# A change to a kernel

A Trainium2 kernel in Tile. Each change is traced through the code before it is run; then its result is given, and at the end why.

## The reference

~~~python
import numpy as np
import jax
import jax.numpy as jnp
def _softmax(x, axis=-1):
    return jax.nn.softmax(x, axis=axis)
def _gelu(x):
    return jax.nn.gelu(x, approximate=True)
def _silu(x):
    return jax.nn.silu(x)
def _sigmoid(x):
    return jax.nn.sigmoid(x)
def _layernorm(x, axis=-1, eps=1e-05):
    m = jnp.mean(x, axis=axis, keepdims=True)
    v = jnp.var(x, axis=axis, keepdims=True)
    return (x - m) / jnp.sqrt(v + eps)
def _scatter_add(tgt, idx, src, axis=0):
    return tgt.at[idx].add(src)
def _segment_sum(src, seg, n):
    return jax.ops.segment_sum(src, seg, n)
kernel_name = 'mk_gnn_preln_d2_gnn_r8_7d0ddf'
def setup_inputs(seed: int=0):
    np.random.seed(seed)
    _w = jnp.asarray
    def _rec_inputs():
        import jax
        import jax.numpy as jnp
        _gk = jax.random.key(seed)
        x = -0.0003019 + 1 * jax.random.normal(jax.random.fold_in(_gk, 1), (1250, 1024), jnp.float32)
        _s = jax.random.randint(jax.random.fold_in(_gk, 2), (20000,), 0, 1250, jnp.int32)
        _d = jax.random.randint(jax.random.fold_in(_gk, 3), (20000,), 0, 1250, jnp.int32)
        _loop = jnp.arange(1250, dtype=jnp.int32)
        src = jnp.concatenate([_s, _d, _loop])
        dst = jnp.concatenate([_d, _s, _loop])
        _o = jnp.argsort(dst, stable=True)
        src = src[_o]
        dst = dst[_o]
        edge_type_2 = jax.random.randint(jax.random.fold_in(_gk, 13), (41250,), 0, 2, jnp.int32)
        return (x, src, dst, edge_type_2)
    x, src, dst, edge_type_2 = _rec_inputs()
    def _L0_gnn_setup():
        import jax, jax.numpy as jnp
        import numpy as np
        D_MODEL = 1024
        D_FF = 286
        NUM_REL = 2
        EPS = 1e-06
        def t5_layer_norm(x, weight):
            var = jnp.mean(jnp.square(x.astype(jnp.float32)), axis=-1, keepdims=True)
            return weight * (x * jax.lax.rsqrt(var + EPS))
        def rgcn_conv(x, edge_index, edge_type, W_rel, W_root, bias):
            N = x.shape[0]
            src, dst = (edge_index[0], edge_index[1])
            h_src = x[src]
            out = x @ W_root + bias
            for r in range(NUM_REL):
                w = (edge_type == r).astype(x.dtype)
                msg = h_src @ W_rel[r] * w[:, None]
                sums = jax.ops.segment_sum(msg, dst, num_segments=N)
                cnt = jax.ops.segment_sum(w, dst, num_segments=N)
                out = out + sums / jnp.maximum(cnt, 1.0)[:, None]
            return out
        key = jax.random.key(seed)
        ks = jax.random.split(key, 8)
        N, E = (2500, 40000)
        hidden_states = jax.random.normal(ks[0], (N, D_MODEL), dtype=jnp.float32)
        edge_index = jax.random.randint(ks[1], (2, E), 0, N, dtype=jnp.int64)
        edge_type = jax.random.randint(ks[2], (E,), 0, NUM_REL, dtype=jnp.int64)
        ln_weight = jnp.ones((D_MODEL,), dtype=jnp.float32)
        W_rel = jax.random.normal(ks[3], (NUM_REL, D_MODEL, D_FF), dtype=jnp.float32) * (1.0 / np.sqrt(D_MODEL))
        W_root = jax.random.normal(ks[4], (D_MODEL, D_FF), dtype=jnp.float32) * (1.0 / np.sqrt(D_MODEL))
        conv_bias = jnp.zeros((D_FF,), dtype=jnp.float32)
        wo_weight = jax.random.normal(ks[5], (D_FF, D_MODEL), dtype=jnp.float32) * (1.0 / np.sqrt(D_FF))
        return {'hidden_states': hidden_states, 'edge_index': edge_index, 'edge_type': edge_type, 'ln_weight': ln_weight, 'W_rel': W_rel, 'W_root': W_root, 'conv_bias': conv_bias, 'wo_weight': wo_weight}
    _L0_gnn_all = _L0_gnn_setup()
    _L0_gnn_in = {k: v for k, v in _L0_gnn_all.items() if k in ('ln_weight', 'W_rel', 'W_root', 'conv_bias', 'wo_weight')}
    del _L0_gnn_all
    def _L1_gnn_setup():
        import jax, jax.numpy as jnp
        import numpy as np
        NEG_SLOPE = 0.1
        EPS = 1e-05
        key = jax.random.key(seed)
        k1, k2, k3, k4, k5 = jax.random.split(key, 5)
        N, E, DIN, DOUT = (1250, 20000, 1024, 1024)
        x = jax.random.normal(k1, (N, DIN), dtype=jnp.float32)
        W = jax.random.normal(k2, (DIN, DOUT), dtype=jnp.float32) * 0.02
        a = jax.random.normal(k3, (1, 2 * DOUT), dtype=jnp.float32) * 0.02
        src = jax.random.randint(k4, (E,), 0, N, dtype=jnp.int64)
        dst = jax.random.randint(k5, (E,), 0, N, dtype=jnp.int64)
        return {'x': x, 'W': W, 'a': a, 'src': src, 'dst': dst}
    _L1_gnn_all = _L1_gnn_setup()
    _L1_gnn_in = {k: v for k, v in _L1_gnn_all.items() if k in ('W', 'a')}
    del _L1_gnn_all
    return {'x': x, 'src': src, 'dst': dst, 'edge_type_2': edge_type_2, 'L0_gnn_ln_weight': _L0_gnn_in['ln_weight'], 'L0_gnn_W_rel': _L0_gnn_in['W_rel'], 'L0_gnn_W_root': _L0_gnn_in['W_root'], 'L0_gnn_conv_bias': _L0_gnn_in['conv_bias'], 'L0_gnn_wo_weight': _L0_gnn_in['wo_weight'], 'L1_gnn_W': _L1_gnn_in['W'], 'L1_gnn_a': _L1_gnn_in['a']}
def reference(x, src, dst, edge_type_2, L0_gnn_ln_weight, L0_gnn_W_rel, L0_gnn_W_root, L0_gnn_conv_bias, L0_gnn_wo_weight, L1_gnn_W, L1_gnn_a):
    import jax
    import jax.numpy as jnp
    def _L0_gnn_ref(hidden_states, edge_index, edge_type, ln_weight, W_rel, W_root, conv_bias, wo_weight):
        import jax, jax.numpy as jnp
        import numpy as np
        D_MODEL = 1024
        D_FF = 286
        NUM_REL = 2
        EPS = 1e-06
        def t5_layer_norm(x, weight):
            var = jnp.mean(jnp.square(x.astype(jnp.float32)), axis=-1, keepdims=True)
            return weight * (x * jax.lax.rsqrt(var + EPS))
        def rgcn_conv(x, edge_index, edge_type, W_rel, W_root, bias):
            N = x.shape[0]
            src, dst = (edge_index[0], edge_index[1])
            h_src = x[src]
            out = x @ W_root + bias
            for r in range(NUM_REL):
                w = (edge_type == r).astype(x.dtype)
                msg = h_src @ W_rel[r] * w[:, None]
                sums = jax.ops.segment_sum(msg, dst, num_segments=N)
                cnt = jax.ops.segment_sum(w, dst, num_segments=N)
                out = out + sums / jnp.maximum(cnt, 1.0)[:, None]
            return out
        norm_x = t5_layer_norm(hidden_states, ln_weight)
        y = jax.nn.elu(rgcn_conv(norm_x, edge_index, edge_type, W_rel, W_root, conv_bias))
        y = y @ wo_weight
        return hidden_states + y
    def _L1_gnn_ref(x, W, a, src, dst):
        import jax, jax.numpy as jnp
        import numpy as np
        NEG_SLOPE = 0.1
        EPS = 1e-05
        N = x.shape[0]
        d = W.shape[1]
        h = x @ W
        a_l, a_r = (a[0, :d], a[0, d:])
        al = h @ a_l
        ar = h @ a_r
        e = jnp.exp(-jax.nn.leaky_relu(al[src] + ar[dst], negative_slope=NEG_SLOPE))
        rowsum = jax.ops.segment_sum(e, src, num_segments=N)
        h_prime = jax.ops.segment_sum(e[:, None] * h[dst], src, num_segments=N)
        h_prime = h_prime / (rowsum[:, None] + EPS)
        return jax.nn.elu(h_prime)
    edge_index = jnp.stack([src, dst])
    h = jnp.maximum(_layernorm(x, axis=-1), 0.0)
    x = x + _L0_gnn_ref(h, edge_index, edge_type_2, L0_gnn_ln_weight, L0_gnn_W_rel, L0_gnn_W_root, L0_gnn_conv_bias, L0_gnn_wo_weight)
    h = jnp.maximum(_layernorm(x, axis=-1), 0.0)
    x = x + _L1_gnn_ref(h, L1_gnn_W, L1_gnn_a, src, dst)
    return x
_drawn_inputs = setup_inputs
def setup_inputs(seed=0):
    import zlib
    import numpy as np
    out = dict(_drawn_inputs(seed))
    spreads = {'L0_gnn_ln_weight': (1.0, 0.2), 'L0_gnn_conv_bias': (0.0, 0.1)}
    factors = {'L1_gnn_a': 8.0}
    for name, (base, spread) in spreads.items():
        noise = np.random.default_rng([zlib.crc32(name.encode()), seed]).standard_normal(out[name].shape)
        drawn = base * np.exp(spread * noise) if base else spread * noise
        out[name] = jnp.asarray(drawn.astype(out[name].dtype))
    for name, factor in factors.items():
        out[name] = (out[name] * factor).astype(out[name].dtype)
    return out
~~~

## The kernel

This version passes the check below. Parts that the changes do not touch are left out, as marked.

~~~python
from contextlib import ExitStack
import concourse.bass as bass
import concourse.tile as tile
from concourse import mybir
from concourse.masks import make_identity
from concourse._compat import with_exitstack
F32 = mybir.dt.float32
F16 = mybir.dt.float16
BF16 = mybir.dt.bfloat16
I32 = mybir.dt.int32
U16 = mybir.dt.uint16
AF = mybir.ActivationFunctionType
ALU = mybir.AluOpType
AX = mybir.AxisListType
PSUM = bass.MemoryType.PSUM
def _bcast_rows(ap, n_part, width, offset=0):
    return bass.AP(tensor=ap.tensor, offset=ap.offset + offset, ap=[[0, n_part], [1, width]])
F32R = mybir.dt.float32r
N = 1250
T = 10
ROWS = [min(128, N - t * 128) for t in range(T)]
PE_ = 125
J = 3
GE = J * PE_
NG = 110
W = 16
NPAD = 1280
def general_arm(tc, out_ctx, x, src, dst, etype, ln_w, w_rel, w_root, conv_bias, wo, w_gat, a_gat, out,
                ident, ones, eps5, eps6, const, wt, xs_full, cnt_raw):
    nc = tc.nc
    ctx = out_ctx
    N, D = x.shape
    E = src.shape[0]
    F = w_root.shape[1]
    P = 125
    T = N // P
    NCH = E // P
    QP = 110
    J = NCH // QP
    U = 8
    KD = D // 128
# ... lines 42 to 45 left out
    xs = [t_[:P] for t_ in xs_full]
    cnt = cnt_raw.bitcast(U16)[:P, :T * 2 * N].rearrange("p (t r n) -> p t r n", t=T, r=2)
    lnw = const.tile([128, KD], F32, name="lnw_g")
    bias = const.tile([P, F], F32, name="bias_g")
    wpool_ctx = ExitStack()
    wo_p = wpool_ctx.enter_context(tc.tile_pool(name="wo_p", bufs=1, side="right"))
    wcat = [w[:, :3 * F] for w in wt]
    wo_sb = wo_p.tile([128, 3, D], F32, name="wo_g")
    with ExitStack() as ec:
        ep = ec.enter_context(tc.tile_pool(name="ep", bufs=1))
# ... lines 56 to 76 left out
        meta = ep.tile([P, NCH + U, 2], F32, name="meta")
# ... lines 78 to 81 left out
        keys = ep.tile([P, T, 2, 128], F16, name="keys")
        nc.gpsimd.iota(keys, pattern=[[P, T], [N, 2], [1, 128]], base=-N, channel_multiplier=0,
                       allow_small_or_imprecise_dtypes=True)
# ... lines 85 to 92 left out
        lo = ep.tile([QP, J], F32, name="lo")
        nc.vector.tensor_reduce(lo, dstf, AX.X, ALU.min)
        nc.vector.tensor_scalar_add(lo, lo, -float(P))
        hi = ep.tile([QP, J], F32, name="hi")
# ... lines 97 to 102 left out
        ends = ep.tile([QP, 2, T, J], F32, name="ends")
# ... lines 104 to 108 left out
        with tc.tile_pool(name="eps", bufs=2, space=PSUM) as eps:
# ... lines 110 to 161 left out
    yh = ctx.enter_context(tc.tile_pool(name="yh", bufs=1))
    ps = ctx.enter_context(tc.tile_pool(name="ps", bufs=2, space=PSUM))
    sm = ctx.enter_context(tc.tile_pool(name="sm", bufs=4))
    def small(name):
        return sm.tile([P, 1], F32, name=name)
# ... lines 167 to 178 left out
        nc.scalar.activation(h, xt, AF.Relu, bias=nmr, scale=rstd)
        return h
    def transposed(work, h, scale):
        hT = work.tile([128, KD, P], F32, name="hT")
        for g in range(KD // 4):
            pt = ps.tile([128, 4, 128], F32, name="tp", bufs=4)
# ... lines 185 to 201 left out
    with tc.tile_pool(name="work1", bufs=1) as work:
# ... lines 203 to 215 left out
        def products(t, kept):
            hT, rms = kept
            py = ps.tile([P, 2, 512], F32, name="mm")
# ... lines 219 to 234 left out
    with tc.tile_pool(name="work2", bufs=1) as work:
# ... lines 236 to 243 left out
                    pt = ps.tile([128, 4, 128], F32, name="tp", bufs=4)
# ... lines 245 to 250 left out
        def means(t, both):
            pm = ps.tile([P, 2, 512], F32, name="mm")
# ... lines 253 to 258 left out
            for r in range(2):
                inv = small("inv")
# ... lines 261 to 271 left out
            pt = ps.tile([128, 4, 128], F32, name="tp", bufs=4)
# ... lines 273 to 277 left out
            po = ps.tile([P, 2, 512], F32, name="mm")
# ... lines 279 to 285 left out
    hs = {}
    n_al = const.tile([P, T], F32, name="n_al")
    n_ar = const.tile([P, T], F32, name="n_ar")
    with tc.tile_pool(name="work3", bufs=1) as work:
        a_sb = work.tile([P, 2, D], F32, name="a_sb", bufs=1)
        nc.scalar.dma_start(a_sb.rearrange("p a d -> p (a d)"), _bcast_rows(a_gat, P, 2 * D))
        def product(t, hT):
            ph = ps.tile([P, 2, 512], F32, name="mm")
# ... lines 294 to 297 left out
            hg = yh.tile([P, D], F32, name=f"h{t}", tag=f"yh{t}")
# ... lines 299 to 306 left out
    with tc.tile_pool(name="work4", bufs=1) as work:
        rows = work.tile([P, T, P], F32, name="rows", bufs=1)
        for g0 in range(0, T, 4):
            n = min(4, T - g0)
            pt = ps.tile([128, 4, 128], F32, name="tp", bufs=4)
# ... lines 312 to 315 left out
        def weights(s, _):
            cols = slice(s * P, (s + 1) * P)
            c = work.tile([P, T, P], F32, name="c")
            nc.vector.tensor_tensor(c, cnt[:, :, 0, cols], cnt[:, :, 1, cols], ALU.add)
            z = work.tile([P, T, P], F32, name="z")
            nc.vector.tensor_tensor(z, rows[:, s:s + 1, :].to_broadcast([P, T, P]),
                                    n_ar[:, :, None].to_broadcast([P, T, P]), ALU.add)
            nc.vector.scalar_tensor_tensor(z, z, 0.1, z, op0=ALU.mult, op1=ALU.min)
            nc.vector.scalar_tensor_tensor(z, c, 1e30, z, op0=ALU.mult, op1=ALU.min)
            nc.scalar.activation(z, z, AF.Exp)
            nc.vector.tensor_mul(c, c, z)
            return c
        def sums(s, c):
            pp = ps.tile([P, 2, 512], F32, name="mm")
            prs = ps.tile([128, 4, 128], F32, name="tp", bufs=4)
            for t in range(T):
                st, sp = t == 0, t == T - 1
                nc.tensor.matmul(prs[:P, 0, 0:1], c[:, t, :], ones[:P], start=st, stop=sp)
                for n in range(2):
                    nc.tensor.matmul(pp[:, n, :], c[:, t, :], hs[t][:, n * 512:(n + 1) * 512],
                                     start=st, stop=sp)
            inv = small("inv")
            nc.vector.tensor_scalar_add(inv, prs[:P, 0, 0:1], 1e-5)
            nc.vector.reciprocal(inv, inv)
            hp = work.tile([P, D], F32, name="hp")
            nc.vector.tensor_scalar(hp, pp.rearrange("p a b -> p (a b)"), inv, None, op0=ALU.mult)
            ex = work.tile([P, D], F32, name="ex")
            nc.vector.tensor_scalar_min(ex, hp, 0.0)
            nc.scalar.activation(ex, ex, AF.Exp)
            nc.vector.scalar_tensor_tensor(ex, ex, -1.0, xs[s], op0=ALU.add, op1=ALU.add)
            nc.vector.scalar_tensor_tensor(ex, hp, 0.0, ex, op0=ALU.max, op1=ALU.add)
# ... lines 347 to 353 stand in the diff
    F = w_root.shape[1]
# ... lines 355 to 360 stand in the diff
    ps = ctx.enter_context(tc.tile_pool(name="ps", bufs=2, space=PSUM))
    sm = ctx.enter_context(tc.tile_pool(name="sm", bufs=4))
    def small(name):
        return sm.tile([128, 1], F32, name=name)
    def bank(name, dtype=F32):
        return ps.tile([128, 4, 128], dtype, name=name, tag="tp", bufs=3)
    def own_bank(name):
        return ps.tile([128, 4, 128], F32, name=name, tag="own", bufs=1)
    def norm_relu(work, xt, n):
# ... lines 370 to 373 left out
        nc.vector.bn_aggr(mv[:n], st[:n])
        rstd = small("rstd")
        nc.scalar.activation(rstd[:n], mv[:n, 1:2], AF.Sqrt, bias=eps5[:n], scale=1.0)
# ... lines 377 to 383 stand in the diff
        hT = work.tile([128, KD, 128], F32, name="hT", bufs=2)
        for g in range(KD // 4):
            pt = bank("tp")
            for i in range(4):
                k = 4 * g + i
                nc.tensor.transpose(pt[:, i, :n], h[:n, k * 128:(k + 1) * 128], ident[:n, :n])
            o = hT[:, 4 * g:4 * g + 4, :n]
            if (g + turn) % 2 == 0:
                nc.scalar.activation(o, pt[:, :, :n], AF.Copy)
            else:
                nc.vector.tensor_copy(o, pt[:, :, :n])
        return hT
# ... lines 396 to 402 stand in the diff
        idle = own_bank("idle")
        for _ in range(12):
            nc.tensor.matmul(idle[:, 0, :], ident, ident, start=True, stop=True)
        loads(0)
        nc.sync.dma_start(rows, edges)
        nc.sync.dma_start(firsts_at, _bcast_rows(firsts, 128, NG))
        loads(1)
        work = c1.enter_context(tc.tile_pool(name="work1", bufs=2))
        c1.enter_context(tc.manual_schedule(
            engines={mybir.EngineType.PE, mybir.EngineType.DVE, mybir.EngineType.Activation}))
        los = {}
        def low_hots(q):
            los[q // 2] = hot.tile([PE_, 128, 2 * J], BF16, name="lo", bufs=2)
# ... lines 416 to 479 left out
                hTs[t] = work.tile([128, KD, 128], F32, name="hT", bufs=2), []
# ... lines 481 to 485 left out
        def scaled(t, g):
            n, (hT, pts) = ROWS[t], hTs[t]
            for i in range(4):
                k = 4 * g + i
                nc.scalar.activation(hT[:, k, :n], pts[g][:, i, :n], AF.Copy, scale=lnw[:, k:k + 1])
        def residual(t):
            n = ROWS[t]
            nc.gpsimd.dma_start(xs[t][:n], hs_.pop(t)[:n], accum_op=ALU.add)
        def first_part(t):
# ... lines 495 to 501 stand in the diff
                y0[:n].rearrange("p (a b) -> p a b", a=2), py[:n, :, F:F + HF], rms[:n],
                bias[:n].rearrange("p (a b) -> p a b", a=2), op0=ALU.mult, op1=ALU.add,
            )
            nc.scalar.activation(yb[:n, 0, :, :F], py[:n, :, :F], AF.Copy, scale=rms[:n])
            nc.gpsimd.memset(yb[:n, 0, :, F:F + 1], 1.0)
        def second_part(t):
            n, py, yb, rms = ROWS[t], pys.pop(t), ybs[t], rmss.pop(t)
            rest = work.tile([128, D], F32, name="rest", tag="rest", bufs=1)[:, :2 * F].rearrange("p (r f) -> p r f", r=2)
# ... lines 510 to 513 left out
        def third_part(t):
            n, rest, yb = ROWS[t], rests_.pop(t), ybs[t]
# ... lines 516 to 526 left out
        nc.vector.scalar_tensor_tensor(keys, block, float(W), d, op0=ALU.mult, op1=ALU.add)
# ... lines 528 to 589 left out
            pys[t] = ps.tile([128, 2, 512], F32, name="mm")
# ... lines 591 to 608 left out
                done = max(done, want)
        for part in (first_part, second_part, third_part):
            part(T - 1)
    wg = wt
# ... lines 613 to 625 stand in the diff
    os2 = [meta[:, 288 * i:288 * i + F] for i in range(2)]
    a_of = [turned("a").rearrange("p k n -> p (k n)") for _ in range(2)]
    def load_weights(k):
        nc.sync.dma_start(w2[k][:, :, :H], w_gat[k * 128:(k + 1) * 128, :].rearrange("p (h c) -> p h c", h=2))
# ... lines 630 to 633 left out
    for (f0, f1), w in zip(FB, wo_of):
        nc.sync.dma_start(w, wo[f0:f1, :])
    for i in range(4):
        nc.sync.dma_start(rest_w[32 * i:32 * i + FR], wo[256:F, :])
    for k in range(2, KD):
# ... lines 639 to 645 stand in the diff
        nc.vector.tensor_tensor(wo4[64:], rest_w[64:], high_w[64:], ALU.subtract)
    def score_column(k, i):
        nc.vector.scalar_tensor_tensor(spare.rearrange("p (h c) -> p h c", h=2), w2[k][:, :, :H], -1.0,
                                       a_of[i].rearrange("p (h c) -> p h c", h=2), op0=ALU.mult,
                                       op1=ALU.mult, accum_out=w2[k][:, i, H:])
    def means(t):
        n = ROWS[t]
        pm = ps.tile([128, 2, 512], F32, name="mm")
# ... lines 654 to 662 left out
        inv = sm.tile([128, 2], F32, name="inv2")
# ... lines 664 to 672 left out
    def elu(t, o):
# ... lines 674 to 679 left out
        high, low = r[:n, 0::2, :FR], r[:n, 1::2, :FR]
# ... lines 681 to 694 left out
    def way_back(t, turned_o):
        n = ROWS[t]
        oT, rT = turned_o
        po = ps.tile([128, 2, 512], F32, name="mm")
        for c in range(2):
            cs = slice(c * 512, (c + 1) * 512)
            for i in range(2):
                nc.tensor.matmul(po[:n, c, :], oT[:, i, :n], wo_of[i][:, cs], start=(i == 0), stop=False)
            nc.tensor.matmul(po[:n, c, :], rT[:, :n], wo4[:, cs], start=False, stop=True)
        return po
# ... lines 705 to 710 stand in the diff
    nc.vector.memset(score, 0.0)
    n_al, n_ar = score[:, 0, :], score[:, 1, :]
    rows = meta[:, D + 2:D + 2 + T * 128].rearrange("p (t n) -> p t n", t=T)
    def three(name):
# ... lines 715 to 728 stand in the diff
        for i, (c0, c1) in enumerate(CUTS):
            o = pp[:n, i, :c1 - c0] if i < 2 else p3[:n, :c1 - c0]
            for k in range(KD):
                nc.tensor.matmul(o, hT[:, k, :n], wg[k][:, c0:c1], start=(k == 0), stop=(k == KD - 1))
        new_h(t)
        hg = hs[t]
# ... lines 735 to 742 stand in the diff
    def weight_sums(k):
        nc.vector.tensor_tensor(t1s[k], w12[k], w11[k], ALU.subtract)
        nc.vector.tensor_tensor(t2s[k], w22[k], t1s[k], ALU.subtract)
        nc.vector.tensor_tensor(t4s[k], w21[k], t2s[k], ALU.subtract)
    def last_weight_sums():
        for k in range(KH):
# ... lines 749 to 762 left out
    def turn_second(i):
# ... lines 764 to 766 left out
        for g in range(2):
            pt = bank("tp")
            p["p2"].append(pt)
            for k in range(4):
                c = 4 * g + k
                nc.tensor.transpose(pt[:, k, :n], h[:n, c * 128:(c + 1) * 128], ident[:n, :n])
        p["s1"], p["s2"] = s12[:, 0], s12[:, 1]
        p["a2"] = turned("a2")
        nc.scalar.activation(p["a2"][:, 4:, :n], p["p2"][1][:, :, :n], AF.Copy)
        nc.vector.tensor_tensor(p["s1"][:, :, :n], p["p2"][0][:, :, :n], p["a2"][:, 4:, :n], ALU.add)
        nc.vector.tensor_tensor(p["s2"], p["s1"], p["a1"][:, :4, :], ALU.subtract)
# ... lines 778 to 784 stand in the diff
        c0, c1 = JS[j]
        for k in range(KH):
            nc.tensor.matmul(o[:a.shape[2], :c1 - c0], a[:, k, :], b[k][:, c0:c1], start=(start and k == 0),
                             stop=(k == KH - 1), skip_group_check=not start)
# ... lines 789 to 823 left out
    def p3(i, j):
# ... lines 825 to 827 left out
        nc.vector.tensor_tensor(o, o, u["z"][:, :u["m"]], ALU.add)
    def row(t):
        pt = bank("tp")
        nc.tensor.transpose(pt[:, 0, :], n_al[:, t:t + 1].to_broadcast([128, 128]), ident)
        nc.vector.tensor_copy(rows[:, t, :], pt[:, 0, :])
# ... lines 833 to 907 stand in the diff
    def turn(t):
        hTs[t] = transposed(work, hs_.pop(t), ROWS[t], 0)
    hs_ = {}
    columns = [(k, i) for k in range(KD) for i in range(2)]
    def some_columns(n):
        for _ in range(n):
            if columns:
                score_column(*columns.pop(0))
    with tc.manual_schedule(
            engines={mybir.EngineType.PE, mybir.EngineType.DVE, mybir.EngineType.Activation}):
# ... lines 918 to 934 left out
    norm(1)
    add_back(T - 2, way_back(T - 2, oTs.pop(T - 2)))
    oTs[T - 1] = turn_back(T - 1, os_.pop(T - 1))
# ... lines 938 to 943 stand in the diff
    add_back(T - 1, way_back(T - 1, oTs.pop(T - 1)))
# ... lines 945 to 956 stand in the diff
    p1(*order[0])
    for (i, j), after in zip(order, order[1:] + [None]):
        p2(i, j)
# ... lines 960 to 966 left out
        if after:
            p1(*after)
            if j == 1:
                turn_second(i + 1)
        p4(i, j)
        p3(i, j)
# ... lines 973 to 990 stand in the diff
    tc: tile.TileContext,
    x: bass.AP,
    src: bass.AP,
    dst: bass.AP,
    etype: bass.AP,
# ... lines 996 to 1007 left out
):
    nc = tc.nc
    D = x.shape[1]
    F = w_root.shape[1]
    KD = D // 128
# ... lines 1013 to 1021 stand in the diff
    def loads(part):
        if part == 0:
            for c in (slice(0, 512), slice(512, D)):
                nc.sync.dma_start(xs[0][:, c], x[:128, c])
        for k in range(1) if part == 0 else range(1, KD):
# ... lines 1027 to 1034 left out
    eps5 = const.tile([128, 1], F32, name="eps5")
    nc.vector.memset(eps5, 1e-5)
    eps6 = const.tile([128, 1], F32, name="eps6")
    nc.vector.memset(eps6, 1e-6)
    ones = const.tile([128, 1], F32, name="ones")
    lnw = const.tile([128, KD], F32, name="lnw")
    nc.scalar.dma_start(lnw, lnw_cols)
    nc.scalar.activation(ones, eps5, AF.Sqrt)
    bias = const.tile([128, F], F32, name="bias")
    ident = const.tile([128, 128], F32, name="ident")
    make_identity(nc, ident)
    n_odd = const.tile([1, 1], I32, name="n_odd")
    meta = const.tile([128, 2376], F32, name="meta")
    parts, at = [], 0
# ... lines 1049 to 1051 left out
    keys = parts[0].rearrange("p (q j) -> p q j", j=J)
    lows = parts[1].bitcast(F16).rearrange("p (q j) -> p q j", j=J)
    hot_ck = parts[2].bitcast(BF16).rearrange("p (q c) -> p q c", c=2 * T)
    iota_lo = parts[3].bitcast(F16).rearrange("p (l j) -> p l j", j=2 * J)
    nc.vector.memset(ones, 1.0)
    iota_key, iota_ck, ck = parts[4].bitcast(F16), parts[5].bitcast(F16), parts[6]
    firsts_at = meta[:, at - NG:at].bitcast(I32)
    nc.gpsimd.iota(iota_key, pattern=[[1, 2 * T * W]], base=0, channel_multiplier=0,
                   allow_small_or_imprecise_dtypes=True)
    nc.gpsimd.iota(iota_lo, pattern=[[1, 128], [0, 2 * J]], base=0, channel_multiplier=0,
                   allow_small_or_imprecise_dtypes=True)
    nc.gpsimd.iota(iota_ck, pattern=[[1, 2 * T]], base=1, channel_multiplier=0,
                   allow_small_or_imprecise_dtypes=True)
# ... lines 1065 to 1075 stand in the diff
        'L0_gnn_conv_bias', 'L0_gnn_wo_weight', 'L1_gnn_W', 'L1_gnn_a']
_OUTS = [((1250, 1024), 'float32')]
def _laid_out(inputs):
    import numpy as _np
# ... lines 1080 to 1087 left out
    }
def kernel(**inputs):
    import numpy as _np
    import concourse.bacc as _bacc
# ... lines 1092 to 1098 stand in the diff
    for name in inputs:
        a = _np.ascontiguousarray(inputs[name])
        arrays[f"in_{name}_dram"] = a
        args.append(nc.dram_tensor(f"in_{name}_dram", a.shape, _mybir.dt.from_np(a.dtype), kind="ExternalInput").ap())
    for i, (shape, dtype) in enumerate(_OUTS):
        dt = _mybir.dt.from_np(_np.dtype(dtype))
        args.append(nc.dram_tensor(f"out_{i}_dram", shape, dt, kind="ExternalOutput").ap())
# ... lines 1106 to 1110 left out
~~~

## The check

Each version is built for the chip and then run in the instruction-level simulator with its race detector on. The run must end, and the outputs must be finite and agree with the reference within bounds. A version can fail by a data race, a semaphore race, a deadlock, NaN or inf, wrong values, a read of memory that it has not written, or a refusal by the build. The simulator fills memory that was never written with NaN and refuses most reads of bytes that still belong to an earlier tile. Tile gives a tile its slot at its first write; tiles of one tag take their slots in the order in which the code first writes them, while other ready work may be reordered; a deadlock over slots is found when the kernel is built.

## Change 1, to the kernel above

~~~diff
--- before.py
+++ after.py
@@ -347,7 +347,7 @@
             nc.sync.dma_start(out[s * P:(s + 1) * P, :], ex)
         in_stages(weights, sums)
 def fast_arm(tc, ctx, edges, firsts, w_root, conv_bias, wo, w_gat, a_gat, out,
-             ident, eps5, eps6, lnw, const, wt, wcat, bias, xs, cnt_raw,
+             ident, eps5, eps6, lnw, const, big, wt, wcat, bias, xs, cnt_raw,
              meta, keys, lows, hot_ck, ck, firsts_at, n_odd, iota_lo, iota_key, iota_ck, loads):
     nc = tc.nc
     D = w_gat.shape[0]
@@ -355,6 +355,7 @@
     KD = D // 128
     HF = F // 2
     FB = [(0, 128), (128, 256)]
+    YW = T * 64 + D // 2 + 1
     cnt = cnt_raw.rearrange("p (h r n) -> p h r n", h=T, r=2)
     cnt_w = cnt_raw.rearrange("p (c n) -> p c n", n=NPAD)
     yh = ctx.enter_context(tc.tile_pool(name="yh", bufs=1))
@@ -377,7 +378,7 @@
         nc.vector.reciprocal(rstd[:n], rstd[:n])
         nmr = small("nmr")
         nc.vector.scalar_tensor_tensor(nmr[:n], mv[:n, 0:1], -1.0, rstd[:n], op0=ALU.mult, op1=ALU.mult)
-        h = work.tile([128, D], F32, name="h")
+        h = work.tile([128, T * 128], F32, name="h")[:, :D]
         nc.scalar.activation(h[:n], xt[:n], AF.Relu, bias=nmr[:n], scale=rstd[:n])
         return h
     def transposed(work, h, n, turn):
@@ -396,7 +397,7 @@
     y0s, ybs = {}, {}
     with ExitStack() as c1:
         hot = c1.enter_context(tc.tile_pool(name="hot", bufs=5))
-        room = [yh.tile([128, F + 3 * (F + 2)], F32, name=f"room{t}", tag=f"yh{t}") for t in (9, 8, 7)]
+        room = [yh.tile([128, YW], F32, name=f"room{t}", tag=f"yh{t}") for t in (9, 8, 7)]
         rows = room[0][:, :3 * NG * J].bitcast(I32).rearrange("p (i q j) -> p i q j", i=3, j=J)
         raw = rows[:PE_]
         first = firsts_at[:PE_]
@@ -495,7 +496,7 @@
             n, py = ROWS[t], pys[t]
             nc.vector.reciprocal(rmss[t][:n], rmss[t][:n])
             rms = rmss[t]
-            y = yh.tile([128, F + 3 * (F + 2)], F32, name=f"y{t}", tag=f"yh{t}")
+            y = yh.tile([128, YW], F32, name=f"y{t}", tag=f"yh{t}")
             y0, yb = y[:, :F], y[:, F:].bitcast(BF16).rearrange("p (s r f) -> p s r f", s=3, r=2)
             y0s[t], ybs[t] = y0, yb
             nc.vector.scalar_tensor_tensor(
@@ -613,13 +614,17 @@
     H = D // 2
     w2 = [w.rearrange("p (h c) -> p h c", h=2) for w in wg]
     work = ctx.enter_context(tc.tile_pool(name="work2", bufs=1))
+    dram = ctx.enter_context(tc.tile_pool(name="dram", bufs=1, space=bass.MemoryType.DRAM))
+    xd = [dram.tile([128, D], F32, name=f"xd{t}") for t in range(T)]
+    one = const.tile([128, 1], F32, name="one")
+    nc.vector.memset(one, 1.0)
     def long_tile(name):
         return work.tile([128, T * 128], F32, name=name, tag="z", bufs=2)
     def turned(name):
         return work.tile([128, KD, 128], F32, name=name, tag="hT", bufs=2)
     wo_of = [long_tile("wo")[:, :D], long_tile("wo")[:, :D]]
     FR = F - 256
-    rest_w = work.tile([128, D], F32, name="rest_w", tag="h")
+    rest_w = work.tile([128, T * 128], F32, name="rest_w", tag="h")[:, :D]
     nc.gpsimd.memset(rest_w, 0.0)
     rests = [meta[:, D + 128 * i:D + 128 * i + 128].rearrange("p (a b) -> p a b", a=4) for i in range(2)]
     nc.gpsimd.memset(meta[:, D:D + 256], 0.0)
@@ -639,7 +644,7 @@
         load_weights(k)
     spare = meta[:, D + 256:D + 256 + D]
     high_w = spare
-    wo4 = work.tile([128, D], F32R, name="wo4")
+    wo4 = work.tile([128, T * 128], F32R, name="wo4")[:, :D]
     def split_rest():
         nc.vector.tensor_scalar(high_w.bitcast(I32), rest_w.bitcast(I32), -4096, None, op0=ALU.bitwise_and)
         nc.vector.tensor_copy(wo4[:64], high_w[:64])
@@ -705,6 +710,7 @@
     def add_back(t, po):
         n = ROWS[t]
         nc.vector.tensor_add(xs[t][:n], xs[t][:n], po[:n].rearrange("p a b -> p (a b)"))
+        nc.sync.dma_start(xd[t][:n], xs[t][:n])
     CUTS = [(0, 342), (342, 684), (684, D + 2)]
     hs = {}
     score = const.tile([128, 2, T], F32, name="score")
@@ -715,14 +721,26 @@
         pp = ps.tile([128, 2, 512], F32, name="mm")
         return pp, bank(name).rearrange("p a b -> p (a b)")
     def new_h(t):
-        hg = yh.tile([128, D + 2], F32, name=f"h{t}", tag=f"yh{t}")
+        hg = big.tile([128, D + 2], F32, name=f"h{t}", tag=f"x{t + 1}") if t % 2 == 0 else long_tile("h")[:, :D + 2]
         hs[t] = hg
         return hg.rearrange("p (h c) -> p h c", h=2)
     def scores(t):
         n = ROWS[t]
         ends = hs[t].rearrange("p (h c) -> p h c", h=2)[:n, :, H]
         nc.vector.tensor_copy(score[:n, :, t], ends)
-        nc.gpsimd.memset(hs[t][:n, H:H + 1], 1.0)
+    CUT = 1.0 - 2.0 ** -13
+    HD = D // 2
+    hhs, parts = {}, []
+    def low(t):
+        return parts[0][:, t * D:t * D + D]
+    def parts_of(t):
+        n = ROWS[t]
+        h = hs.pop(t).rearrange("p (h c) -> p h c", h=2)[:n, :, :H]
+        if t not in hhs:
+            hhs[t] = big.tile([128, D + 2], F32R, name=f"hh{t}", tag=f"x{t}")
+        hh, hl = (v[:n].rearrange("p (h c) -> p h c", h=2) for v in (hhs[t][:, :D], low(t)))
+        nc.scalar.activation(hh, h, AF.Copy, scale=CUT / 4096.0)
+        nc.vector.scalar_tensor_tensor(hl, hh.bitcast(F32), -4096.0, h, op0=ALU.mult, op1=ALU.add)
     def product(t, hT):
         n = ROWS[t]
         pp, p3 = three("p3")
@@ -735,8 +753,16 @@
         nc.scalar.activation(hg[:n, :684].rearrange("p (a b) -> p a b", a=2), pp[:n, :, :342], AF.Copy)
         nc.vector.tensor_copy(hg[:n, 684:], p3[:n, :342])
         scores(t)
-    slots = [cnt[:, s, 0, :D + 2].bitcast(F32) for s in range(T)] + [meta[:, :H + 1], meta[:, H + 1:D + 2]]
-    t1s, t2s, t4s = slots[0:4], slots[4:8], slots[8:12]
+    by_dsts, slots, t1s, t2s, t4s = [], [], [], [], []
+    def new_places():
+        for s in range(T):
+            v = yh.tile([128, YW], F32, name=f"d{s}", tag=f"yh{s}")
+            by_dsts.append(v[:, :T * 64].bitcast(F16))
+            slots.append(v[:, T * 64:])
+        slots.extend([meta[:, :H + 1], meta[:, H + 1:D + 2]])
+        t1s.extend(slots[0:4])
+        t2s.extend(slots[4:8])
+        t4s.extend(slots[8:12])
     KH = KD // 2
     w11, w12 = ([w2[k][:, i, :] for k in range(KH)] for i in range(2))
     w21, w22 = ([w2[KH + k][:, i, :] for k in range(KH)] for i in range(2))
@@ -778,7 +804,9 @@
     def rest_of_pair(i):
         p, n = pairs[i], ROWS[2 * i + 1]
         nc.vector.tensor_tensor(p["a2"][:, :4, :n], p["a1"][:, :4, :n], p["p2"][0][:, :, :n], ALU.subtract)
-        p["s4"] = s4
+        s4 = (big.tile([128, D + 2], F32, name="s4", tag=f"x{2 * i}") if i < T // 2 - 1 else
+              work.tile([128, T * 128], F32, name="s4", tag="h"))
+        p["s4"] = s4[:, :KH * 128].rearrange("p (k n) -> p k n", k=KH)
         nc.vector.tensor_tensor(p["s4"], p["a1"][:, 4:, :], p["s2"], ALU.subtract)
     JS = [(0, 257), (257, H + 1)]
     def seventh(o, a, b, j, start):
@@ -833,75 +861,119 @@
     def by_dst(s):
         tot = cnt[:, s, 0, :]
         nc.vector.tensor_tensor(tot, tot, cnt[:, s, 1, :], ALU.add)
-        nc.sync.dma_start_transpose(cnt[:, s, 1, :].rearrange("p (t n) -> p t n", t=T), tot)
-    zs = {}
-    def weights(s, t0, t1):
-        if s not in zs:
-            zs[s] = long_tile("z").rearrange("p (t n) -> p t n", t=T)
-        c = cnt[:, s, 1, :].rearrange("p (t n) -> p t n", t=T)[:, t0:t1]
-        z = zs[s][:, t0:t1, :]
-        nc.vector.tensor_tensor(z, rows[:, s:s + 1, :].to_broadcast([128, t1 - t0, 128]),
-                                n_ar[:, t0:t1, None].to_broadcast([128, t1 - t0, 128]), ALU.add)
-        nc.vector.scalar_tensor_tensor(z, z, 0.1, z, op0=ALU.mult, op1=ALU.min)
-        nc.vector.scalar_tensor_tensor(z, c, 1e30, z, op0=ALU.mult, op1=ALU.min)
-        nc.scalar.activation(z, z, AF.Exp)
-        nc.vector.tensor_mul(z, c, z)
-    def finish(s, inv, parts):
+        nc.sync.dma_start_transpose(by_dsts[s].rearrange("p (t n) -> p t n", t=T), tot)
+    def place(ap, t0=0):
+        v = ap.rearrange("p (t n) -> p t n", n=128)
+        return t0, t0 + v.shape[1], v
+    def wide(name, tag):
+        return work.tile([128, T * 128], F32R, name=name, tag=tag)
+    sets, early = [{}, {}], []
+    def raw(s):
+        if s < 2:
+            return [place(early[0]), place(slots[s][:, :256], 8)]
+        return [place(slots[0][:, :HD]), place(slots[1][:, :HD], 4), place(slots[2][:, :256], 8)]
+    def tenth(s):
+        if s < 2:
+            return [place(early[1]), place(slots[s][:, 256:HD], 8)]
+        return [place(slots[3][:, :HD]), place(slots[4][:, :HD], 4), place(slots[2][:, 256:HD], 8)]
+    zsum = [bias[:, i * 128:i * 128 + 128] for i in range(2)]
+    def at(form, a, b):
+        for t0, t1, v in form:
+            if t0 <= a and b <= t1:
+                return v[:, a - t0:b - t0]
+    def each(a, b, *forms):
+        ends = sorted({a, b} | {e for f in forms for t in f for e in t[:2] if a < e < b})
+        for t0, t1 in zip(ends, ends[1:]):
+            yield t0, t1, [at(f, t0, t1) for f in forms]
+    def add_scores(s, a=0, b=T):
+        for t0, t1, (z,) in each(a, b, raw(s)):
+            nc.vector.tensor_tensor(z, rows[:, s:s + 1, :].to_broadcast([128, t1 - t0, 128]),
+                                    n_ar[:, t0:t1, None].to_broadcast([128, t1 - t0, 128]), ALU.add)
+    def take_tenth(s, a=0, b=T):
+        for t0, t1, (z, y) in each(a, b, raw(s), tenth(s)):
+            nc.scalar.activation(y, z, AF.Copy, scale=0.1)
+    def leaky(s, a=0, b=T):
+        for t0, t1, (z, y) in each(a, b, raw(s), tenth(s)):
+            nc.vector.tensor_tensor(z, z, y, ALU.min)
+    def exps(s, a=0, b=T):
+        for t0, t1, (z,) in each(a, b, raw(s)):
+            nc.scalar.activation(z, z, AF.Exp)
+    def times_counts(s, a=0, b=T):
+        for t0, t1, (z, c) in each(a, b, raw(s), [(0, T, by_dsts[s].rearrange("p (t n) -> p t n", t=T))]):
+            nc.vector.scalar_tensor_tensor(z, z, 3e38, c, op0=ALU.min, op1=ALU.mult)
+    def sum_weights(s):
+        z, y = raw(s), by_dsts[s].bitcast(F32).rearrange("p (t n) -> p t n", n=128)
+        add = nc.gpsimd.tensor_add
+        if s < 2:
+            add(y[:, :4], at(z, 0, 4), at(z, 4, 8))
+        else:
+            add(y[:, :4], z[0][2], z[1][2])
+        add(y[:, :2], y[:, :2], y[:, 2:4])
+        add(y[:, :2], y[:, :2], at(z, 8, 10))
+        add(zsum[s % 2], y[:, 0], y[:, 1])
+    def high_parts(s, a=0, b=T):
+        for t0, t1, (z, h) in each(a, b, raw(s), sets[s % 2]["h"]):
+            nc.scalar.activation(h, z, AF.Copy, scale=CUT)
+    def low_parts(s, a=0, b=T):
+        for t0, t1, (z, h, l) in each(a, b, raw(s), sets[s % 2]["h"], sets[s % 2]["l"]):
+            nc.vector.tensor_tensor(l, z, h.bitcast(F32), ALU.subtract)
+    def differences(s, a=0, b=T):
+        for t0, t1, (h, l, m) in each(a, b, *(sets[s % 2][i] for i in "hlm")):
+            nc.vector.scalar_tensor_tensor(m, l.bitcast(F32), -4096.0, h.bitcast(F32), op0=ALU.mult, op1=ALU.add)
+    def third_form(engine, t):
+        n = ROWS[t]
+        engine.tensor_tensor(hms[t][:n, :D], low(t)[:n].bitcast(F32), hhs[t][:n, :D].bitcast(F32), ALU.subtract)
+    sums_of = {}
+    def open_block(s, c, banks=None):
+        if banks is None:
+            p = ps.tile([128, 2, 512], F32, name="mm")
+            banks = p[:, 0, :], p[:, 1, :]
+        sums_of[s, c] = banks
+        n, x = ROWS[s], buffers(s, c)[2]
+        nc.sync.dma_start(x[:n], xd[s][:n, c * HD:c * HD + HD])
+    def multiply(s, c, forms, a=0, b=T):
+        n, banks = ROWS[s], sums_of[s, c]
+        for t in range(a, b):
+            k = ROWS[t]
+            for f in forms:
+                h = low(t) if f == "l" else (hhs if f == "h" else hms)[t]
+                nc.tensor.matmul(banks[f == "m"][:n], at(sets[s % 2][f], t, t + 1)[:k, 0, :n],
+                                 h[:k, c * HD:c * HD + HD], start=(t == 0 and f in "hm"),
+                                 stop=(t == T - 1 and f in "lm"), skip_group_check=True)
+    rowsums, invs = {}, {}
+    def sum_rows(s):
+        rowsums[s] = own_bank("rowsum")
+        nc.tensor.matmul(rowsums[s][:ROWS[s], 0, 0:1], zsum[s % 2][:, :ROWS[s]], one, start=True, stop=True)
+    def inverse(s):
         n = ROWS[s]
-        low, high = wt[s % 2], wt[2 + s % 2]
-        for p, c0, c1 in parts:
-            shape = dict(a=p.shape[1]) if len(p.shape) == 3 else None
-            lo, hi = low[:n, c0:c1], high[:n, c0:c1]
-            if shape:
-                lo, hi = (v.rearrange("p (a b) -> p a b", **shape) for v in (lo, hi))
-            nc.vector.tensor_scalar(lo, p, inv[:n], 0.0, op0=ALU.mult, op1=ALU.min)
-            nc.scalar.activation(hi, p, AF.Relu, scale=inv[:n])
-        lo, hi = low[:n, :D + 1], high[:n, :D + 1]
-        low, high = (v[:n].rearrange("p (h c) -> p h c", h=2)[:, :, :H] for v in (low, high))
-        nc.scalar.activation(lo, lo, AF.Exp)
-        nc.gpsimd.tensor_add(high, high, xs[s][:n].rearrange("p (h c) -> p h c", h=2))
-        nc.vector.scalar_tensor_tensor(lo, lo, -1.0, hi, op0=ALU.add, op1=ALU.add)
-        nc.sync.dma_start(out[s * 128:s * 128 + n, :].rearrange("p (h c) -> p h c", h=2), low)
-    def finish_last(s, inv, p, h0, h1, c0, c1):
+        invs[s] = inv = small("inv")
+        nc.vector.tensor_scalar_add(inv[:n], rowsums.pop(s)[:n, 0, 0:1], 1e-5)
+        nc.vector.reciprocal(inv[:n], inv[:n])
+    def buffers(s, c):
+        return ends[3 * c:3 * c + 3]
+    def first_sum(s, c):
         n = ROWS[s]
-        lo, hi, x = (w[:n].rearrange("p (h c) -> p h c", h=2)[:, h0:h1, c0:c1]
-                     for w in (wt[s % 2], wt[2 + s % 2], xs[s]))
-        nc.vector.tensor_scalar(hi, p, inv[:n], 0.0, op0=ALU.mult, op1=ALU.max)
-        nc.scalar.activation(lo, p, AF.Exp, scale=inv[:n])
-        nc.vector.tensor_add(hi, hi, x)
-        nc.vector.scalar_tensor_tensor(lo, lo, 1.0, hi, op0=ALU.min, op1=ALU.add)
-        nc.sync.dma_start(out[s * 128:s * 128 + n, :].rearrange("p (h c) -> p h c", h=2)[:, h0:h1, c0:c1], lo)
-    def sums(s):
+        nc.scalar.activation(buffers(s, c)[0][:n], sums_of[s, c][0][:n], AF.Copy, scale=4097.0)
+    def join(s, c):
         n = ROWS[s]
-        z = zs.pop(s)
-        def inverse(rowsum):
-            inv = small("inv")
-            nc.vector.tensor_scalar_add(inv[:n], rowsum, 1e-5)
-            nc.vector.reciprocal(inv[:n], inv[:n])
-            return inv
-        if s < T - 1:
-            pp, p3 = three("p3")
-            for t in range(T):
-                for i, (c0, c1) in enumerate(CUTS):
-                    c1 = min(c1, D + 1)
-                    o = pp[:n, i, :c1 - c0] if i < 2 else p3[:n, :c1 - c0]
-                    nc.tensor.matmul(o, z[:ROWS[t], t, :n], hs[t][:ROWS[t], c0:c1], start=(t == 0),
-                                     stop=(t == T - 1))
-            finish(s, inverse(pp[:n, 1, H - 342:H - 341]), [(pp[:n, :, :342], 0, 684), (p3[:n, :341], 684, D + 1)])
+        r = buffers(s, c)[0][:n]
+        nc.vector.tensor_add(r, r, sums_of.pop((s, c))[1][:n])
+    def elu_parts(s, c, quick=False):
+        n = ROWS[s]
+        r, e, x = (v[:n] for v in buffers(s, c))
+        nc.gpsimd.tensor_scalar_add(x, x, -1.0)
+        nc.scalar.activation(e, r, AF.Exp, scale=invs[s][:n])
+        if quick:
+            nc.vector.tensor_scalar(r, r, invs[s][:n], 0.0, op0=ALU.mult, op1=ALU.max)
+            nc.vector.tensor_add(r, r, x)
         else:
-            nc.gpsimd.tensor_scalar_add(xs[s][:n], xs[s][:n], -1.0)
-            QH = 448
-            for i, (h0, h1, c0, c1) in enumerate([(1, 2, 0, QH), (0, 1, 0, QH), (0, 2, QH, H)]):
-                p = bank("p3").rearrange("p a b -> p (a b)")
-                o = p[:n, :QH + 1] if i == 0 else p[:n, :(h1 - h0) * (c1 - c0)]
-                for t in range(T):
-                    h = hs[t][:ROWS[t]]
-                    cols = h[:, H:H + 1 + QH] if i == 0 else h.rearrange("p (h c) -> p h c", h=2)[:, h0:h1, c0:c1]
-                    nc.tensor.matmul(o, z[:ROWS[t], t, :n], cols, start=(t == 0), stop=(t == T - 1))
-                if i == 0:
-                    inv = inverse(o[:, 0:1])
-                    o = o[:, 1:]
-                finish_last(s, inv, o.rearrange("p (h c) -> p h c", h=h1 - h0), h0, h1, c0, c1)
+            nc.scalar.activation(r, r, AF.Relu, scale=invs[s][:n])
+            nc.gpsimd.tensor_add(r, r, x)
+    def put_out(s, c):
+        n = ROWS[s]
+        r, e, x = (v[:n] for v in buffers(s, c))
+        nc.vector.scalar_tensor_tensor(e, e, 1.0, r, op0=ALU.min, op1=ALU.add)
+        nc.sync.dma_start(out[s * 128:s * 128 + n, c * HD:c * HD + HD], e)
     os_, oTs, hTs = {}, {}, {}
     def norm(t):
         hs_[t] = norm_relu(work, xs[t], ROWS[t])
@@ -938,6 +1010,7 @@
     turn(1)
     norm(2)
     with tc.issue_after(copied[T - 1]):
+        new_places()
         for s in range(T):
             by_dst(s)
     product(0, hTs.pop(0))
@@ -945,12 +1018,16 @@
     with tc.issue_after(copied[T - 1]):
         for k in range(KH):
             weight_sums(k)
-    s12 = work.tile([128, 2, KH, 128], F32, name="s12", tag="wo4")
-    s4 = long_tile("s4")[:, :KH * 128].rearrange("p (k n) -> p k n", k=KH)
+    s12 = work.tile([128, T * 128], F32, name="s12", tag="wo4")[:, :D].rearrange("p (i k n) -> p i k n", i=2, k=KH)
+    parts.append(big.tile([128, T * NPAD], F32R, name="parts", tag="cnt"))
+    for i, f in enumerate("lh"):
+        sets[0][f] = [place(parts[0][:, T * D + i * T * 128:T * D + (i + 1) * T * 128])]
     turn_first(1)
     norm(3)
     product(1, hTs.pop(1))
     last_weight_sums()
+    for t in range(2):
+        parts_of(t)
     turn_second(1)
     rest_of_pair(1)
     order = [(i, j) for i in range(1, T // 2) for j in range(2)]
@@ -973,18 +1050,112 @@
         if j == 1:
             if after:
                 rest_of_pair(i + 1)
-            for t in (2 * i, 2 * i + 1):
-                scores(t)
-            for t in range(0 if i == 1 else 2 * i, 2 * i + 2):
-                row(t)
+            if after:
+                for t in (2 * i, 2 * i + 1):
+                    scores(t)
+                    parts_of(t)
+                for t in range(0 if i == 1 else 2 * i, 2 * i + 2):
+                    row(t)
             if i == T // 2 - 2:
-                weights(0, 0, T - 2)
-    weights(0, T - 2, T)
-    weights(1, 0, T)
-    for s in range(T):
-        if s >= 1 and s + 1 < T:
-            weights(s + 1, 0, T)
-        sums(s)
+                early += [big.tile([128, D + 2], F32, name="early", tag="x8")[:, :D], long_tile("early")[:, :D]]
+                for s in range(2):
+                    add_scores(s, 0, T - 2)
+                    take_tenth(s, 0, T - 2)
+                    leaky(s, 0, T - 2)
+                    exps(s, 0, T - 2)
+                    times_counts(s, 0, T - 2)
+                    if s == 0:
+                        high_parts(s, 0, T - 2)
+                        low_parts(s, 0, T - 2)
+    ends = [slots[i][:, :HD] for i in range(5, 9)] + [meta[:, i * HD:i * HD + HD] for i in range(2)]
+    hms = {k: big.tile([128, D + 2], F32R, name=f"hm{k}", tag=f"w{k}") for k in range(T - 2)}
+    A, B = T - 2, T
+    with tc.manual_schedule(
+            engines={mybir.EngineType.PE, mybir.EngineType.DVE, mybir.EngineType.Activation}):
+        for t in range(4):
+            third_form(nc.gpsimd, t)
+        for c in range(2):
+            open_block(0, c)
+        multiply(0, 0, "hl", 0, A)
+        for t in (A, A + 1):
+            scores(t)
+        hhs[A] = work.tile([128, KD * 128], F32R, name="hh8", tag="hT", bufs=2)
+        parts_of(A)
+        hhs[A + 1] = big.tile([128, D + 2], F32R, name="hh9", tag="x9")
+        parts_of(A + 1)
+        sets[1]["h"], sets[1]["l"] = [place(wide("zh", "wo4"))], [place(wide("zl", "h"))]
+        high_parts(1, 0, A)
+        low_parts(1, 0, A)
+        for t in (A, A + 1):
+            row(t)
+        multiply(0, 1, "hl", 0, A)
+        for s in range(2):
+            add_scores(s, A, B)
+            take_tenth(s, A, B)
+        for s in range(2):
+            leaky(s, A, B)
+            exps(s, A, B)
+        for s in range(2):
+            times_counts(s, A, B)
+            sum_weights(s)
+            high_parts(s, A, B)
+        for i in (1, 0):
+            sets[i]["m"] = [place(work.tile([128, T * 128], F32R, name="zm", tag="z", bufs=2))]
+        for s in range(2):
+            low_parts(s, A, B)
+        hms[A] = work.tile([128, KD * 128], F32R, name="hm8", tag="hT", bufs=2)
+        hms[A + 1] = big.tile([128, D + 2], F32R, name="hm9", tag="x8")
+        differences(0)
+        for t in range(4, T):
+            third_form(nc.vector, t)
+        pair = [bank("tp").rearrange("p a b -> p (a b)") for _ in range(2)]
+        open_block(1, 0, pair)
+        multiply(1, 0, "hl", 0, A)
+        for s, c in ((0, 0), (0, 1), (1, 0)):
+            multiply(s, c, "hl", A, B)
+        first_sum(0, 0)
+        multiply(0, 0, "m")
+        sum_rows(0)
+        for s in range(T):
+            if s:
+                if s + 1 < T:
+                    high_parts(s + 1)
+                if s > 1:
+                    open_block(s, 0)
+                join(s - 1, 1)
+                elu_parts(s - 1, 1)
+                if s + 1 < T:
+                    low_parts(s + 1)
+                    differences(s + 1)
+                put_out(s - 1, 1)
+            if s + 2 < T:
+                add_scores(s + 2)
+                take_tenth(s + 2)
+            if s:
+                if s > 1:
+                    multiply(s, 0, "hl")
+                first_sum(s, 0)
+                multiply(s, 0, "m")
+                sum_rows(s)
+                open_block(s, 1)
+                multiply(s, 1, "hl")
+            else:
+                differences(1)
+            join(s, 0)
+            inverse(s)
+            elu_parts(s, 0)
+            if s + 2 < T:
+                leaky(s + 2)
+                exps(s + 2)
+            put_out(s, 0)
+            if s + 2 < T:
+                times_counts(s + 2)
+                sum_weights(s + 2)
+            first_sum(s, 1)
+            multiply(s, 1, "m")
+        join(T - 1, 1)
+        elu_parts(T - 1, 1, quick=True)
+        put_out(T - 1, 1)
 @with_exitstack
 def gnn_kernel(
     ctx: ExitStack,
@@ -1013,9 +1184,11 @@
     assert x.shape[0] == N and NG * GE == src.shape[0] and F % 2 == 0
     const = ctx.enter_context(tc.tile_pool(name="const", bufs=1))
     big = ctx.enter_context(tc.tile_pool(name="big", bufs=1))
-    xs = [big.tile([128, D], F32, name=f"x{t}", tag=f"x{t}") for t in range(T)]
-    cnt_raw = big.tile([128, 2 * T * NPAD], F16, name="cnt")
-    wt = [big.tile([128, D + 2], F32, name=f"w{k}") for k in range(KD)]
+    def large_tiles():
+        return ([big.tile([128, D + 2], F32, name=f"x{t}", tag=f"x{t}")[:, :D] for t in range(T)],
+                big.tile([128, 2 * T * NPAD], F16, name="cnt", tag="cnt"),
+                [big.tile([128, D + 2], F32, name=f"w{k}", tag=f"w{k}") for k in range(KD)])
+    xs, cnt_raw, wt = large_tiles()
     wcat = [w[:, :3 * F].rearrange("p (r f) -> p r f", r=2) for w in wt]
     def load_x(t):
         nc.sync.dma_start(xs[t][:ROWS[t]], x[t * 128:t * 128 + ROWS[t], :])
@@ -1065,11 +1238,12 @@
     nc.gpsimd.memset(cnt_raw.rearrange("p (c n) -> p c n", n=NPAD)[:, :, N:], 0.0)
     with ExitStack() as arm:
         fast_arm(tc, arm, edges, firsts, w_root, conv_bias, wo, w_gat, a_gat, out, ident, eps5, eps6, lnw, const,
-                 wt, wcat, bias, xs, cnt_raw, meta, keys, lows, hot_ck, ck, firsts_at, n_odd, iota_lo, iota_key, iota_ck,
+                 big, wt, wcat, bias, xs, cnt_raw, meta, keys, lows, hot_ck, ck, firsts_at, n_odd, iota_lo, iota_key, iota_ck,
                  loads)
     odd = nc.values_load(n_odd, min_val=0, max_val=8192)
     with tc.If(odd > 0):
         with ExitStack() as arm:
+            xs, cnt_raw, wt = large_tiles()
             general_arm(tc, arm, x, src, dst, etype, ln_w, w_rel, w_root, conv_bias, wo, w_gat, a_gat, out,
                         ident, ones, eps5, eps6, const, [w[:, :D] for w in wt], xs, cnt_raw)
 _INS = ['x', 'src', 'dst', 'edge_type_2', 'L0_gnn_ln_weight', 'L0_gnn_W_rel', 'L0_gnn_W_root',
@@ -1092,7 +1266,8 @@
     import concourse.tile as _tile
     from concourse import mybir as _mybir
     from concourse.bass_utils import run_bass_kernel_spmd as _run
-    nc = _bacc.Bacc("TRN2", target_bir_lowering=False, num_devices=1)
+    nc = _bacc.Bacc("TRN2", target_bir_lowering=False, num_devices=1,
+                      dynamic_dma_scratch_size=8192)
     inputs = {name: _np.asarray(inputs[name]) for name in _INS}
     inputs.update(_laid_out(inputs))
     arrays, args = {}, []
~~~

### Trace

**Step 1, the hunks in order.**
- `fast_arm` takes `big`. `YW = 640 + 512 + 1 = 1153` floats.
- `h` in `norm_relu` becomes 1280 wide, sliced to `D`.
- `room` and `y` in tags `yh{t}` go from 1150 to 1153 floats.
- New DRAM tiles `xd[t]`, new `one`; `rest_w` and `wo4` become 1280 wide.
- `add_back` also stores `xs[t]` to `xd[t]`.
- `new_h` uses tag `x{t+1}` (even t) or tag `z` (odd t). `parts_of` splits h into `hhs[t]` and `low(t)`.
- `new_places` puts `by_dsts` and `slots` in `yh{s}`.
- `s4` moves to `x{2i}`, or tag `h` for the last pair.
- `by_dst` transposes into `by_dsts[s]`. The final stage is rewritten with split F32R operands and `zsum`, and reads `xd` back.
- `parts` takes tag `cnt`; `early` takes `x8` and tag `z`; the tail runs in a manual schedule.
- `large_tiles()` is called again in the general arm. The DMA scratch becomes 8192.

**Step 2, sizes.** `parts` is 12800 x 4 = 51200 B, the same as `cnt`: 2 x 10 x 1280 x 2 = 51200. The low parts end at column 10240, and two 1280-column sets end at 12800, an exact fit. A `yh` slot holds 640 words of counts (1280 fp16) plus 513 words, which sum to 1153. The split `y` takes 286 + 867 = 1153, so it fits. The growth seen is about 2 KiB in `work2`, 320 B in `x` tags and 320 B in `yh`, against 8 KiB taken from the scratch. The work1 and hot pools are partly left out, so no total can be formed.

**Step 3, tags `x`.** Is `xs[t]` overwritten before its readers? `new_h(0)` takes `x1`; `norm(1)` comes earlier, and `add_back(1)` stores the tile to `xd[1]`. `parts_of(0)` writes `x0` while reading h0 in `x1`; `parts_of(1)` then takes `x1` after h0 was popped and read. For pair 1, `s4` is in `x2`, h2 in `x3`; `parts_of(2)` takes `x2` after the products of pair 1, and `parts_of(3)` takes `x3` after h2 is read. Pairs 2 and 3 repeat this. For pair 4, `s4` is in tag `h`, h8 in `x9`, `early[0]` in `x8`, and `hh8` in `hT`. The residual is read back only through `xd`, so no dead `xs` is read here.

**Step 4, tag `cnt`.** `parts` is first written in `parts_of(0)`. The reads of `cnt` by the ten `by_dst` calls stand earlier, and the tile's release waits on them. Counts are afterwards read from `by_dsts`.

**Step 5, tag `z`, two slots.** `wo_of` ends at the last `way_back`. Then come h1, h3, h5, h7, the `early` tile and h9. The `zm` tiles are created for 1 and then 0, but `differences(0)` writes first. Slots are given at first write, so that is harmless. It needs a released slot: `early[1]` is last read by `leaky` and h9 by `parts_of(9)`, both before. The lines 789 to 823 that may use more long tiles are left out.

**Step 6, PSUM.** `mm` takes 2 x 2 banks, `tp` 3 and `own` 1, which makes 8. At the start of the tail, (0,0) and (0,1) hold both `mm` tiles. Block (1,0) uses two `tp` banks after the `row` calls. At s = 1, `open_block(1, 1)` reuses the tile of (0,0), whose `join(0, 0)` is earlier. For "h" then "l" in bank 0, `start` stands only at t = 0 of "h" and `stop` at t = 9 of "l"; "m" has its own bank. Splitting the t range 0..7 and 8..9 keeps one start per bank. By the PSUM page of the Trainium skill a start clears only its bank, so the other group survives.

**Step 7, operands.** `hh`, `hl`, `zh`, `zl`, `zm` and `hm` are F32R on both sides of a matmul; `zsum` and `one` are both F32. Gpsimd touches only SBUF: `third_form`, `sum_weights`, `elu_parts`. The vector op in `join` has one PSUM input.

**Step 8, algebra of the split.** With hh = cut·h/4096, `hl = h - 4096*hh`; `hm = hl - hh`; `zl = z - zh`, and `zm = zh - 4096*zl`. Bank 0 holds zh·hh + zl·hl; bank 1 holds zm·hm. 4097·(zh·hh + zl·hl) + (zh - 4096 zl)(hl - hh) = 4096 zh·hh + zh·hl + zl·hl + 4096 zl·hh = (zh + zl)(4096 hh + hl). That is z·h, so the formula holds.

**Step 9, the weights of blocks 0 and 1.** `raw(s)` for `s < 2` returns `[place(early[0]), place(slots[s][:, :256], 8)]`. Only the 8..9 part is indexed by s; t = 0..7 is the same `early[0]` for both blocks. Is each block's content consumed before the other overwrites it?
- Pair 3, s = 0: `add_scores` through `times_counts` over 0..7 leave block 0's weights in `early[0]`. `high_parts` and `low_parts` copy them into `sets[0]`.
- Pair 3, s = 1: `add_scores(1, 0, 8)` overwrites `early[0]`, and `times_counts` leaves block 1's weights. `high_parts(1, 0, A)` reads them later, which is right.
- Tail: `for s in range(2): times_counts(s, A, B); sum_weights(s)`. `sum_weights(0)` executes `add(y[:, :4], at(z, 0, 4), at(z, 4, 8))` with `z = raw(0)`, so it reads `early[0]`, which now holds block 1.

**Step 10, does another line save block 0's sum?** The only writer of `zsum[0]` before `sum_rows(0)` is `sum_weights(0)`. No sum stands between the two trips in pair 3. `zsum[0]` therefore holds block 1's weights for t = 0..7 plus block 0's for t = 8, 9. Tile's dependencies follow program order, so no race arises; the value is stale by construction. `sum_rows(0)` and `inverse(0)` then give `invs[0]` for rows 0..127 from mostly block 1 rows, while the numerator uses the right `sets[0]`.

**Step 11, size of the error.** Row i is divided by roughly the row sum of node 128 + i. The weights are exponentials of attention scores, with `L1_gnn_a` scaled by 8, so row sums differ by large factors between nodes. All 128 rows are mis-scaled. Some `exp(r * inv)` might overflow; the denominators stay at 1e-5 or above.

**Step 12, the rest.** `raw(2)` over `slots[0..2]` starts after `low_parts` of blocks 0 and 1. `hm9` takes `x8` after the last read of `early[0]`. For s >= 2 sets are private and `zsum[s % 2]` is rewritten after `sum_rows(s)`: `sum_weights(s + 2)` follows it. These places close.

**Step 13, weighing.** One fault is certain on every schedule: the row sum of block 0 reads block 1's weights. Nothing printed shows a race, a slot deadlock or an unwritten read earlier. An overflow inside `Exp` is only possible. The forecast is finite but wrong values in rows 0 to 127.

Verdict before the run: it gives wrong values (chance of passing: 7 in 100).

### Result

The version gave wrong values.

~~~text
output 0 (1250, 1024): relative error 3.014e-01 (under 2e-2 is asked for); farthest at (65, 158): 6.952304840087891 for -3.6382343769073486
~~~

## Trying a fix

Steps 9 to 11 found it: row 65 of (65, 158) is in block 0, whose `invs[0]` comes from the overwritten `early[0]`; hence 6.952 for -3.638 and 3.014e-01. The eight-part sum must be taken before block 1 enters; the dead counts in `by_dsts[s]` can hold it.

~~~diff
--- before.py
+++ after.py
@@ -905,7 +905,5 @@
         z, y = raw(s), by_dsts[s].bitcast(F32).rearrange("p (t n) -> p t n", n=128)
         add = nc.gpsimd.tensor_add
-        if s < 2:
-            add(y[:, :4], at(z, 0, 4), at(z, 4, 8))
-        else:
+        if s >= 2:
             add(y[:, :4], z[0][2], z[1][2])
         add(y[:, :2], y[:, :2], y[:, 2:4])
@@ -1065,4 +1063,6 @@
                     exps(s, 0, T - 2)
                     times_counts(s, 0, T - 2)
+                    partial = by_dsts[s].bitcast(F32).rearrange("p (t n) -> p t n", n=128)
+                    nc.gpsimd.tensor_add(partial[:, :4], at(raw(s), 0, 4), at(raw(s), 4, 8))
                     if s == 0:
                         high_parts(s, 0, T - 2)
~~~

Each block's partial sum is now read from `early[0]` before the next `add_scores` may write it. It fills words 0 to 511 of `by_dsts[s]`, the spent counts of t = 0..7; the counts of t = 8 and 9 lie in words 512 to 639 and survive. No space is added. The remaining risk is a second numeric fault behind this one, since the message names only the farthest element; block 0 alone plausibly explains it. Chance of passing: 90 in 100.

The patched version gave wrong values.

~~~text
output 0 (1250, 1024): relative error 3.001e-01 (under 2e-2 is asked for); farthest at (65, 158): 7.004406929016113 for -3.6382343769073486
~~~

### A second try, on top of the first

The first try mended a real stale read, but its patch fell short: 3.014e-01 only became 3.001e-01, and (65, 158) stayed farthest. A second fault in block 0, columns 0 to 511, was left. `buffers(s, c)` ignores `s`, so `open_block(0, 0)` and `open_block(1, 0, pair)` both load `slots[7][:, :HD]`. The second puts `xd[1]` over `xd[0]` before `elu_parts(0, 0)` adds it: row 65 gets the residual of row 193, hence 7.004 for -3.638. The loop then skips `open_block` for s = 1, so `elu_parts(1, 0)` subtracts 1.0 twice. The change's early `open_block(1, 0, pair)` set this off. A repair needs the early banks but a load after block 0's use; the loop's start of s = 1 supplies that without another buffer.

~~~diff
--- before.py
+++ after.py
@@ -1110,5 +1110,5 @@
             third_form(nc.vector, t)
         pair = [bank("tp").rearrange("p a b -> p (a b)") for _ in range(2)]
-        open_block(1, 0, pair)
+        sums_of[1, 0] = pair
         multiply(1, 0, "hl", 0, A)
         for s, c in ((0, 0), (0, 1), (1, 0)):
@@ -1121,6 +1121,5 @@
                 if s + 1 < T:
                     high_parts(s + 1)
-                if s > 1:
-                    open_block(s, 0)
+                open_block(s, 0, sums_of.get((s, 0)))
                 join(s - 1, 1)
                 elu_parts(s - 1, 1)
~~~

Block 0 now keeps `xd[0]` until `elu_parts(0, 0)` has used it, and block 1 gets a fresh `xd[1]` at the start of s = 1. The lookup returns `pair` for block 1 and None later, so new banks are still made for s above 1. Each later load follows the previous use of its buffer. No space or bank is added. A third numeric fault remains possible, but wrong residuals over about five percent of the output fit the size of the error. Chance of passing: 92 in 100.

The patched version passed the check.

The run confirms both patches together; the second was not run without the first, and the patched version was not run on a chip. It cures the fault and gives up the early load of block 1's residual and some freedom to overwrite `early[0]`.

Corrections: "hence 6.952" credits the row sum with what mostly came from the residual. "`elu_parts(1, 0)` subtracts 1.0 twice": `elu_parts(0, 0)` takes the first. "about five percent" omits block 1's equal area.

## Why change 1 failed

The deciding rule is program order: a read returns the last write that stands before it. Tile orders the accesses faithfully, so a chip would compute the same wrong values (not run).

Before the change each block had its own `z` tile from `long_tile("z")`, the row sum came from a column of ones in `hs[t]`, and the residual was read straight from `xs[s]`. No block could replace another's values there.

The trace in hindsight. The forecast was right. Steps 9 and 10 decided it, with a real fault that the patched version removes, but they found only one of two, and the smaller: mending it alone moved the relative error from 3.014e-01 to 3.001e-01. Step 6 placed block (1,0) in two `tp` banks without following the residual load in `open_block`. Step 12, headed "the rest", leaves out the x buffer of `buffers(s, c)`. It says that for s >= 2 the sets are private, but `sets[s % 2]` is shared by all blocks of one parity; only the order of the calls keeps them apart. Step 13 says "wrong values in rows 0 to 127"; rows 128 to 255, columns 0 to 511, were also 1 too low. Step 5 rests partly on left-out lines for the order of the `z` tiles. The result settles the space doubt of step 2 and the slot doubt of step 5.

To carry over. When a change pipelines blocks through shared buffers, list for each buffer every block's write and last read in program order, including loads tucked into a helper that is called early for another purpose.
